# A change to a kernel

A Trainium2 kernel in raw Bass. Each change is traced through the code before it is run; then its result is given, and at the end why.

## The inputs

From the reference program:

~~~python
kernel_name = 'mk_vit_tower_postln_d1_tok_img768_r4_0e045a'
~~~

The reference program's inputs, by name, type and shape:

~~~text
x: float32 [64, 3, 224, 224]
L0_tok_W: float32 [192, 768]
L0_attn_log_slope: float32 [12]
L0_attn_Wq: float32 [192, 192]
L0_attn_Wk: float32 [192, 192]
L0_attn_Wv: float32 [192, 192]
L0_attn_Wo: float32 [192, 192]
L0_attn_Wg1: float32 [192, 16]
L0_attn_Wg2: float32 [16, 192]
L0_attn_ln_w: float32 [192]
L0_attn_ln_b: float32 [192]
L0_ffn_slots: float32 [64, 192]
L0_ffn_scale: float32 [64]
L0_ffn_fc1_weight: float32 [64, 192, 768]
L0_ffn_fc1_bias: float32 [64, 768]
L0_ffn_fc2_weight: float32 [64, 768, 192]
L0_ffn_fc2_bias: float32 [64, 192]
L0_ffn_norm_weight: float32 [192]
~~~

## The kernel

This version passes the check below. Parts that the changes do not touch are left out, as marked.

~~~python
from contextlib import ExitStack
import concourse.bass as bass
from concourse import mybir
F32 = mybir.dt.float32
F32R = mybir.dt.float32r
ALU = mybir.AluOpType
ACT = mybir.ActivationFunctionType
AX = mybir.AxisListType.X
NB, C_IN, IMG, PATCH = 64, 3, 224, 16
GRID = IMG // PATCH
TOK = GRID * GRID
T = TOK // 2
PT = 2 * TOK
NP = NB // 2
D = 192
KP = PATCH * PATCH * C_IN // 128
G = D // 2
# ... lines 18 to 23 stand in the diff
FJ = F // 128
NU = S // 2
RING = 6
# ... lines 27 to 34 stand in the diff
UH = HG // 2
# ... lines 36 to 42 stand in the diff
    y2_dram = nc.dram_tensor("y2_dram", [S, 2, NP, D], F32, kind="Internal").ap()
    y2_rows = y2_dram.rearrange("(u s) a p d -> u (s a p) d", s=2)
    out_v = out.rearrange("b t d -> (b t) d").rearrange("(p x m) d -> p m x d", x=4, m=T)
    with ExitStack() as ctx:
        def sb(name, shape):
            return ctx.enter_context(nc.sbuf_tensor(name, shape, F32))
# ... lines 49 to 55 stand in the diff
        assert region_at % 32 == 0, region_at
        fence = sb("fence", [128, REGION])
        def placer(at):
            at = [at]
            def place(name, shape, dtype=F32):
                size = 4
                for n in shape[1:]:
                    size *= n
                t = nc.alloc_sbuf_tensor_at(name, shape, dtype, offset=at[0])
                at[0] += -(-size // 32) * 32
                assert at[0] <= region_at + 4 * fence.shape[1], (name, at[0] - region_at)
                return t
            return place
        place = placer(region_at)
# ... lines 70 to 76 stand in the diff
        kh, kl = place("kh", [G, 2, PT], F32R), place("kl", [G, 2, PT], F32R)
        qT, ql = place("qT", [G, 2, PT]), place("ql", [G, 2, PT])
        qh = place("qh", [G, 2, PT], F32R)
        qmh, qml = place("qmh", [G, 2, HG, PT], F32R), place("qml", [G, 2, HG, PT], F32R)
        qd = place("qd", [G, 2, 2, T])
# ... lines 82 to 95 stand in the diff
        w1v, w2v = [], []
        for n in range(RING):
# ... lines 98 to 102 left out
        ybuf = place("ybuf", [G + 1, 2, 2, 2, NB])
        place = placer(region_at)
        y2r = place("y2r", [128, NP, D])
        place = placer(region_at + REST * 4 * (4 * F + 2 * FJ * D))
# ... lines 107 to 110 left out
        hb = sb("hb", [T, 4, D])
# ... lines 112 to 116 left out
        wo = sb("wo", [G, 2, D])
        slT = sb("slT", [G, 2, S])
        mask = sb("mask", [G, HG])
        slope, rslope = sb("slope", [T, H]), sb("rslope", [G, 2])
# ... lines 121 to 123 left out
        lnw, lnb, nw = sb("lnw", [T, D]), sb("lnb", [T, D]), sb("nw", [T, D])
        slst = sb("slst", [S, 4])
# ... lines 126 to 129 left out
        expo = sb("expo", [128, 4, 4])
        ve = sb("ve", [128, 3 + DEEP, 4])
        Ls, Es, Dn = sb("Ls", [128, TOK]), sb("Es", [128, TOK]), sb("Dn", [128, TOK])
        lmx, lneg, lsum, lrec = (sb(n, [128, 1]) for n in ("lmx", "lneg", "lsum", "lrec"))
        DT = sb("DT", [T, 2, 128])
        Lc, Ec, Cn = (sb(n, [T, 4, S]) for n in ("Lc", "Ec", "Cn"))
        cmx, csum, crec = (sb(n, [T, 4]) for n in ("cmx", "csum", "crec"))
        ysb = sb("ysb", [128, D])
        warm = sb("warm", [1, 2])
# ... lines 139 to 148 stand in the diff
        xh_rdy, xl_rdy = sem("xh_rdy"), sem("xl_rdy")
        hTh_rdy, hTl_rdy = sem("hTh_rdy"), sem("hTl_rdy")
        k_mm, k_sb = sem("k_mm"), sem("k_sb")
        kh_rdy, kl_rdy = sem("kh_rdy"), sem("kl_rdy")
# ... lines 153 to 161 stand in the diff
        pv_mm, og_sb = sem("pv_mm"), sem("og_sb")
        wo_mm = sem("wo_mm")
        mv1_rdy, rstd1_rdy = sem("mv1_rdy"), sem("rstd1_rdy")
        t1_rdy, t2_rdy = sem("t1_rdy"), sem("t2_rdy")
# ... lines 166 to 172 left out
        lg_mm, Ls_rdy, lmx_rdy, lneg_rdy = (sem(n) for n in ("lg_mm", "Ls_rdy", "lmx_rdy", "lneg_rdy"))
# ... lines 174 to 177 left out
        y_mm, y_sb, yT_mm, yT_sb = sem("y_mm"), sem("y_sb"), sem("yT_mm"), sem("yT_sb")
        cb_mm, cb_sb, comb_stored = sem("cb_mm"), sem("cb_sb"), sem("comb_stored")
        w_loaded = [sem(f"w_loaded{n}") for n in range(RING)]
        ybuf_rdy, fc1_mm, gelu_rdy = sem("ybuf_rdy"), sem("fc1_mm"), sem("gelu_rdy")
# ... lines 182 to 207 left out
        def phase3(eng, step):
            for n in range(DEEP):
                step(n, n, 0)
            with eng.Fori(1, NP // DEEP) as w:
                for n in range(DEEP):
                    step(DEEP * w + n, n, w)
        def at_start(w):
            return isinstance(w, int) and w == 0
# ... lines 216 to 230 stand in the diff
                sp.dma_start(w1v[n][0:G + 1], fc1[u]).then_inc(w_loaded[n], 16)
                sp.dma_start(w2v[n][:, :, :, :], fc2[u]).then_inc(w_loaded[n], 16)
            def store_h2(j):
                sp.wait_ge(h2_rdy, 4 * j + 4)
                sp.dma_start(h2_dram[j], h2[:, :, :]).then_inc(h2_stored, 16)
            def store_comb(j):
                sp.wait_ge(cb_sb, j + 1)
                sp.dma_start(comb_dram[j], cst[:, :]).then_inc(comb_stored, 16)
            def load_x(i):
                sp.wait_ge(xl_rdy, KP * i)
                sp.dma_start(x_sb[:, :, :], xT[i]).then_inc(x_loaded, 16)
# ... lines 242 to 254 left out
            sp.wait_ge(hT_mm, 2 * NP)
            load_weights(0, 0)
            sp.wait_ge(g_mm, 2 * NP)
            load_weights(1, 1)
            store_h2(NP - 2)
            sp.wait_ge(sc_mm, 4 * UNITS * NP)
            load_weights(2, 2)
            store_comb(NP - 3)
            sp.wait_ge(qd_rdy, 2 * NP)
# ... lines 264 to 266 left out
            sp.wait_ge(pv_mm, 4 * NP)
            sp.wait_ge(og_sb, 2 * NP)
# ... lines 269 to 271 left out
            def load_comb(p, n):
                sp.dma_start(cbuf[:, n], comb_dram[p]).then_inc(cbuf_loaded[n], 16)
            def load_h2(p, n):
                sp.dma_start(h2r[:, n], h2_dram[p]).then_inc(h2r_loaded[n], 16)
            def slot_step(u, n, more):
                sp.wait_ge(y2st_rdy, u + 1)
                sp.dma_start(y2_rows[u], y2st[:, n % 2, :]).then_inc(y2_stored[n % 2], 16)
# ... lines 279 to 285 left out
            sp.wait_ge(h2_stored, 16 * NP)
            sp.wait_ge(comb_stored, 16 * NP)
# ... lines 288 to 292 left out
            for par in range(2):
                sp.wait_ge(y2_stored[par], 16 * NU // 2)
            for n in range(DEEP):
                c = slice(n * NP // DEEP, (n + 1) * NP // DEEP)
                for a in range(2):
                    sp.dma_start(y2r[64 * a:64 * a + 64, c, :], y2_dram[:, a, c, :]).then_inc(y2r_loaded[n], 16)
            with sp.Fori(0, NP // DEEP - 1) as w:
                for n in range(DEEP):
                    p = DEEP * w + n
                    sp.wait_ge(cmb_mm, p + 1)
                    load_comb(p + DEEP, n)
                    sp.wait_ge(res_rdy, p + 1)
                    load_h2(p + DEEP, n)
            for n in range(DEEP):
                sp.wait_ge(out_stored[n], 16 * (NP // DEEP))
        @block.gpsimd
        def _(pool):
# ... lines 310 to 317 left out
            pool.wait_ge(ident_st, 1)
            pool.affine_select(out=ident[:, :], in_=ident[:, :], compare_op=ALU.not_equal, fill=1.0, base=0,
                               pattern=[[-1, 128]], channel_multiplier=1).then_inc(ident_st, 1)
            pool.wait_ge(mask_st, 1)
            pool.affine_select(out=mask[:, :], in_=mask[:, :], compare_op=ALU.is_ge, fill=0.0, base=0,
                               pattern=[[-HD, HG]], channel_multiplier=1).then_inc(mask_st, 1)
            pool.wait_ge(mask_st, 2)
            pool.affine_select(out=mask[:, :], in_=mask[:, :], compare_op=ALU.is_ge, fill=0.0, base=HD - 1,
# ... lines 326 to 345 stand in the diff
                if d and not a:
                    dispatch_shift(i - 2)
                if a:
                    pool.wait_ge(qh_rdy, i + 1)
                    pool.tensor_tensor(ql[:, :, :], qT[:, :, :], qh[:, :, :].bitcast(F32), ALU.subtract)\
                        .then_inc(ql_rdy, 1)
# ... lines 352 to 365 stand in the diff
                    dispatch_shift(i - 2)
                if d:
                    dispatch_weights(i - 2)
                if more:
                    split_x(i + 1, range(KP // 2, KP))
# ... lines 371 to 374 left out
            def first_norm(j):
                pool.wait_ge(mv1_rdy, 4 * j + 4)
                pool.tensor_tensor(ve[0:T, 0], mv1[:, :, 1], expo[0:T, 3], ALU.add).then_inc(ve1_rdy, 1)
                pool.wait_ge(ve1_rdy, j + 1)
                pool.tensor_tensor(rstd1[:, :], ve[0:T, 0], expo[0:T, 0], ALU.pow).then_inc(rstd1_rdy, 1)
            def second_norm(j):
                pool.wait_ge(mv2_rdy, 4 * j + 4)
                pool.tensor_tensor(ve[0:T, 1], mv2[:, :, 1], expo[0:T, 3], ALU.add).then_inc(ve2_rdy, 1)
                pool.wait_ge(ve2_rdy, j + 1)
                pool.tensor_tensor(rstd2[:, :], ve[0:T, 1], expo[0:T, 0], ALU.pow).then_inc(rstd2_rdy, 1)
                pool.wait_ge(rstd2_rdy, j + 1)
                pool.tensor_tensor(ms[:, :], mv2[:, :, 1], rstd2[:, :], ALU.mult).then_inc(ms_rdy, 1)
                pool.wait_ge(ms_rdy, 2 * j + 1)
                pool.tensor_tensor(ms[:, :], ms[:, :], rstd2[:, :], ALU.mult).then_inc(ms_rdy, 1)
                pool.wait_ge(ms_rdy, 2 * j + 2)
                pool.tensor_tensor(ve[0:T, 2], ms[:, :], expo[0:T, 3], ALU.add).then_inc(ve3_rdy, 1)
                pool.wait_ge(ve3_rdy, j + 1)
                pool.tensor_tensor(rr[:, :], ve[0:T, 2], expo[0:T, 0], ALU.pow).then_inc(rr_rdy, 1)
            def tokens(j):
                pool.wait_ge(nrm_rdy, j + 1)
                pool.tensor_tensor(invn[:, :], nrm[:, :], expo[0:T, 0], ALU.pow).then_inc(invn_rdy, 1)
# ... lines 396 to 399 left out
            def dispatch_shift(j):
                pool.wait_ge(lmx_rdy, j + 1)
                pool.tensor_tensor(lneg[:, :], lmx[:, :], expo[:, 2, 0:1], ALU.mult).then_inc(lneg_rdy, 1)
            def dispatch_weights(j):
                pool.wait_ge(lrec_rdy, j + 1)
                pool.tensor_tensor(Dn[:, :], Es[:, :], lrec[:, 0:1].to_broadcast([128, TOK]), ALU.mult).then_inc(Dn_rdy, 1)
            def combine_weights(j):
                pool.wait_ge(crec_rdy, j + 1)
                pool.tensor_tensor(Cn[:, :, :], Ec[:, :, :], crec[:, :].unsqueeze(2).to_broadcast([T, 4, S]),
# ... lines 409 to 420 stand in the diff
                pool.tensor_tensor(ve[0:T, 3 + n], mv3[:, n, :, 1], expo[0:T, 3], ALU.add).then_inc(ve4_rdy, 1)
                pool.wait_ge(ve4_rdy, p + 1)
                pool.tensor_tensor(rstd3[:, n], ve[0:T, 3 + n], expo[0:T, 0], ALU.pow).then_inc(rstd3_rdy, 1)
# ... lines 424 to 430 left out
            with pool.Fori(0, NP // DEEP - 1) as w:
# ... lines 432 to 435 left out
                    bias(p + DEEP, n)
            for n in range(DEEP):
# ... lines 438 to 444 stand in the diff
            act.activation(kdec[:, :], slope[:, :], ACT.Exp, scale=left[:, 0:1]).then_inc(tables, 1)
# ... lines 446 to 452 stand in the diff
                act.wait_ge(x_loaded, 16 * i + 16)
                c = slice(k * KP // 2, (k + 1) * KP // 2)
                act.activation(xh[:, c], x_sb[:, c], ACT.Copy).then_inc(xh_rdy, 1)
            for k in range(2):
                round_x(0, k)
            def step(i, a, c, d, d_before, more):
                if a:
                    act.wait_ge(hT_mm, 2 * i + 1)
                    act.activation(hT[:, 0], ps[0:G, 0, 0:PT], ACT.Copy).then_inc(hT_sb, 1)
                    act.wait_ge(hT_sb, 2 * i + 1)
                    act.activation(hTh[:, 0], hT[:, 0], ACT.Copy).then_inc(hTh_rdy, 1)
                if d:
                    act.wait_ge(tokT_mm, i - 1)
                    act.activation(tokT[:, :, :], ps[0:G, 5:7, 0:PT], ACT.Copy).then_inc(tokT_sb, 1)
                if a:
                    act.wait_ge(hT_mm, 2 * i + 2)
# ... lines 469 to 477 stand in the diff
                        act.wait_ge(q_mm, 2 * i + g + 1)
                        act.activation(qT[:, g], ps[0:G, g, 0:PT], ACT.Silu).then_inc(q_sb, 1)
                    act.wait_ge(q_sb, 2 * i + 2)
                    act.activation(qh[:, :, :], qT[:, :, :], ACT.Copy).then_inc(qh_rdy, 1)
                    for g in range(2):
                        act.wait_ge(k_mm, 2 * i + g + 1)
# ... lines 484 to 516 stand in the diff
                act.wait_ge(y_mm, j + 1)
                act.activation(ysb[:, :], ps[:, 7, 0:D], ACT.Copy).then_inc(y_sb, 1)
                if d_before:
                    act.wait_ge(comb_stored, 16 * j)
                act.wait_ge(cb_mm, j + 1)
                act.activation(cst[:, :], ps[:, 4, 0:TOK], ACT.Copy).then_inc(cb_sb, 1)
                act.wait_ge(yT_mm, j + 1)
                for k in range(2):
# ... lines 525 to 532 stand in the diff
            def slot_step(u, n, v):
                act.wait_ge(fc1_mm, u + 1)
# ... lines 535 to 537 left out
            def out_step(p, n, w):
# ... lines 539 to 542 left out
                for t in range(4):
                    act.activation(o_sb[:, n, t], res[:, n, t], ACT.Identity,
                                   bias=nb3[:, n, t:t + 1], scale=rstd3[:, n, t:t + 1]).then_inc(o_rdy, 1)
# ... lines 546 to 549 left out
        def _(dve):
            dve.memset(ident[:, :], 0.0).then_inc(ident_st, 1)
# ... lines 552 to 561 stand in the diff
            dve.wait_ge(sl_st, 3)
            dve.reciprocal(slst[:, 2:3], slst[:, 1:2]).then_inc(sl_st, 1)
# ... lines 564 to 581 stand in the diff
                dve.wait_ge(wo_mm, 2 * j + x + 1)
                for t in (2 * x, 2 * x + 1):
                    dve.bn_stats(st1[:, t, :], ps[0:T, 2 + x, (t % 2) * D:(t % 2) * D + D])
            def first_norm(j, d):
# ... lines 586 to 590 left out
                for t in range(4):
                    dve.wait_ge(mv1_rdy, 4 * j + t + 1)
                    dve.scalar_tensor_tensor(t2[0:T, t], ps[0:T, 2 + t // 2, (t % 2) * D:(t % 2) * D + D],
                                             mv1[:, t, 0:1], lnw[:, :], ALU.subtract, ALU.mult)\
                        .then_inc(t1_rdy, 1)
            def residual(j):
                dve.wait_ge(rstd1_rdy, j + 1)
                for t in range(4):
# ... lines 599 to 604 stand in the diff
                dve.drain()
                for t in range(4):
                    dve.bn_aggr(mv2[:, t, :], st2[:, t, :]).then_inc(mv2_rdy, 1)
            def second_norm(j):
                dve.wait_ge(mv2_rdy, 4 * j + 4)
                dve.wait_ge(rstd2_rdy, j + 1)
                if not (isinstance(j, int) and j == 0):
                    dve.wait_ge(h2_stored, 16 * j)
                for t in range(4):
                    dve.tensor_scalar(h2[0:T, t], t2[0:T, t], mv2[:, t, 0:1], rstd2[:, t:t + 1],
                                      ALU.subtract, ALU.mult).then_inc(h2_rdy, 1)
            def slot_tokens(j, d):
# ... lines 617 to 619 left out
                for t in range(4):
                    dve.wait_ge(h2_rdy, 4 * j + t + 1)
                    dve.scalar_tensor_tensor(xn[0:T, t], h2[0:T, t], rr[:, t:t + 1], nw[:, :],
                                             ALU.mult, ALU.mult).then_inc(xn_rdy, 1)
# ... lines 624 to 629 left out
                dve.tensor_scalar(nrm[:, :], ss[:, :], EPS * EPS, None, ALU.max).then_inc(nrm_rdy, 1)
            def decay(i, k, units=range(UNITS)):
# ... lines 632 to 634 left out
                for u in units:
                    h0 = UNIT[u][0]
                    dve.wait_ge(sc_mm, 4 * UNITS * i + UNITS * k + u + 1)
                    src = ps[0:T, 2 + (UNITS * k + u) % SC_BANKS, 0:UH * T].rearrange("p (h n) -> p h n", h=UH)
                    dst = p_sb[:, k % 2, u].rearrange("p (h n) -> p h n", h=UH)
                    dve.tensor_tensor(dst, src, dec[:, g * HG + h0:g * HG + h0 + UH], ALU.mult).then_inc(p_rdy, 1)
# ... lines 641 to 648 stand in the diff
                dve.scalar_tensor_tensor(og[:, g], gt[:, g], 1.0, ps[0:G, 5 + g, 0:PT],
                                         ALU.add, ALU.mult).then_inc(og_sb, 1)
            def maxima(j):
                dve.wait_ge(Ls_rdy, j + 1)
                dve.reduce_max(lmx[:, :], Ls[:, :], AX).then_inc(lmx_rdy, 1)
                dve.wait_ge(lt_mm, j + 1)
                lt = ps[0:T, 0, 0:256].rearrange("p (x s) -> p x s", s=S)
                dve.reduce_max(cmx[:, :], lt, AX).then_inc(cmx_rdy, 1)
                dve.wait_ge(cmx_rdy, j + 1)
                dve.tensor_tensor(Lc[:, :, :], lt, cmx[:, :].unsqueeze(2).to_broadcast([T, 4, S]),
                                  ALU.subtract).then_inc(Lc_rdy, 1)
# ... lines 660 to 666 left out
            def step(i, a, c, d, d_before, more):
# ... lines 668 to 670 left out
                for g in range(2):
                    if c and g == 0:
                        statistics(i - 1, 0)
                    if a:
                        dve.wait_ge(hTh_rdy, 2 * i + g + 1)
                        dve.tensor_tensor(hTl[:, g], hT[:, g], hTh[:, g].bitcast(F32), ALU.subtract)\
                            .then_inc(hTl_rdy, 1)
                if c:
                    statistics(i - 1, 1)
# ... lines 680 to 689 stand in the diff
                                          ps[0:T, 5 + x, 0:2 * D].rearrange("p (t d) -> p t d", t=2),
                                          lnb[:, :].unsqueeze(1).to_broadcast([T, 2, D]), ALU.add)\
# ... lines 692 to 705 stand in the diff
                                      ps[0:G, 6, 0:4 * G].rearrange("p (x h d) -> p x h d", x=4, h=HG),
                                      mask[:, :].unsqueeze(1).unsqueeze(3).to_broadcast([G, 4, HG, HD]),
                                      ALU.mult).then_inc(s_sb, 1)
# ... lines 709 to 715 left out
                if c:
                    second_norm(i - 1)
# ... lines 718 to 721 left out
                    slot_tokens(i - 1, d)
# ... lines 723 to 728 stand in the diff
                dve.tensor_copy(hgT[:, :, :].rearrange("p (x j) b -> p x (j b)", x=2), ps[:, 2:4, 0:FH])\
# ... lines 730 to 735 left out
            def out_step(p, n, w):
# ... lines 737 to 750 left out
                if not (at_start(w) and n == 0):
                    shift(p - 1, (n - 1) % DEEP)
            def shift(p, n):
                dve.wait_ge(rstd3_rdy, p + 1)
                dve.scalar_tensor_tensor(nb3[:, n], mv3[:, n, :, 0], -1.0, rstd3[:, n],
                                         ALU.mult, ALU.mult).then_inc(nb3_rdy, 1)
            phase3(dve, out_step)
# ... lines 758 to 788 stand in the diff
                    for k in range(2):
                        mm = pe.matmul(ps[0:T, 2 + x, (t % 2) * D:(t % 2) * D + D],
                                       og[0:G, k, t * T:(t + 1) * T], wo[0:G, k], start=(k == 0), stop=(k == 1))
                mm.then_inc(wo_mm, 1)
            def embed(i, g, c):
                if c:
                    pe.wait_ge(g_sb, 2 * i - 1 + g)
                for k in range(KP):
                    if g == 0:
                        pe.wait_ge(xl_rdy, KP * i + k + 1)
                    c = slice(g * G, (g + 1) * G)
                    mm = product(ps[0:G, g, 0:PT], wh[:, k, c], wl[:, k, c], xh[:, k], xl[:, k],
                                 k == 0, k == KP - 1)
                mm.then_inc(hT_mm, 1)
            def scores(i, k, c):
                g, a = ORDER[k]
# ... lines 805 to 810 stand in the diff
                        pe.wait_ge(p_rdy, 4 * UNITS * i + unit - SC_BANKS + 1)
# ... lines 812 to 816 left out
                    n = slice(a * TOK + mt * T, a * TOK + mt * T + T)
                    h = slice(h0, h0 + UH)
                    product(ps[0:T, 2 + unit % SC_BANKS, 0:UH * T].rearrange("p (h n) -> p h n", h=UH),
# ... lines 820 to 825 stand in the diff
                        mm = pe.transpose(ps[0:T, 5, a * D + g * G:a * D + (g + 1) * G],
                                          kT[:, g, a * TOK:a * TOK + T], ident[0:G, 0:G])
# ... lines 828 to 857 left out
            def slot_inputs_turned(j):
# ... lines 859 to 861 left out
                mm.then_inc(yT_mm, 1)
# ... lines 863 to 874 left out
            def logits(j):
# ... lines 876 to 880 left out
                mm.then_inc(lg_mm, 1)
            def logits_turned(j):
                pe.wait_ge(Ls_rdy, j + 1)
# ... lines 884 to 898 left out
            def step(i, a, c, d, d_before, more):
# ... lines 900 to 913 left out
                if a:
# ... lines 915 to 917 left out
                    for t in range(4):
                        for k in range(2):
                            mm = pe.transpose(ps[0:T, 5 + t // 2, (t % 2) * D + k * G:(t % 2) * D + (k + 1) * G],
# ... lines 921 to 934 stand in the diff
                            mm = pe.matmul(ps[0:T, 4 + 3 * (t // 2), (t % 2) * D:(t % 2) * D + D],
# ... lines 936 to 944 stand in the diff
                if d:
                    if a:
                        pe.wait_ge(v_sb, 2 * i + 2)
                    else:
# ... lines 949 to 954 stand in the diff
                    logits_turned(i - 2)
# ... lines 956 to 968 left out
                if d:
                    if not a:
                        pe.wait_ge(cb_sb, i - 2)
                    combine_turned(i - 2)
# ... lines 973 to 978 stand in the diff
                    pe.wait_ge(y2st_rdy, u - 1)
# ... lines 980 to 984 left out
            def slot_step(u, n, v):
                start = isinstance(u, int) and u == 0
                pe.wait_ge(w_loaded[n], 32 * v + 32)
                pe.wait_ge(ybuf_rdy, u + 1)
# ... lines 989 to 1009 left out
            def out_step(p, n, w):
                pe.wait_ge(cbuf_loaded[n], 16 * w + 16)
                pe.wait_ge(y2b_rdy, p + 1)
                if not at_start(w):
                    pe.wait_ge(res_rdy, p + 1 - DEEP)
                for t in range(4):
                    a, k = t // 2, t % 2
                    mm = pe.matmul(ps[0:T, 2 * n + a, k * D:(k + 1) * D],
                                   cbuf[64 * a:64 * a + 64, n, k * T:(k + 1) * T],
# ... lines 1019 to 1025 stand in the diff
    from concourse.bass_utils import run_bass_kernel_spmd
    g = {k: np.asarray(v) for k, v in inputs.items()}
    x = g["x"].reshape(NP, 2, C_IN, GRID, PATCH, GRID, PATCH).transpose(0, 4, 6, 2, 1, 3, 5)
# ... lines 1029 to 1038 stand in the diff
        "ln_w": g["L0_attn_ln_w"],
        "ln_b": g["L0_attn_ln_b"],
        "slots": g["L0_ffn_slots"],
        "scale": g["L0_ffn_scale"].reshape(S, 1),
        "fc1": np.concatenate([
            g["L0_ffn_fc1_weight"].reshape(NU, 2, 2, G, F).transpose(0, 3, 1, 2, 4),
            np.stack([np.zeros((NU, 1, 2, F), np.float32), g["L0_ffn_fc1_bias"].reshape(NU, 1, 2, F)], axis=3),
# ... lines 1046 to 1059 left out
~~~

## The check

Each version is built for the chip and then run in the instruction-level simulator with its race detector on. The run must end, and the outputs must be finite and agree with the reference within bounds. A version can fail by a data race, a semaphore race, a deadlock, NaN or inf, wrong values, a read of memory that it has not written, or a refusal by the build. The simulator fills memory that was never written with NaN and refuses most reads of bytes that still belong to an earlier tile.

## Change 1, to the kernel above

~~~diff
--- before.py
+++ after.py
@@ -18,6 +18,9 @@
 H = 12
 HD = D // H
 HG = H // 2
+RANK = 16
+ZL, ZT = 32, 64
+ZK = ZT + RANK
 S = 64
 F = 768
 FH = F // 2
@@ -27,8 +30,8 @@
 TURNS, REST = NU // RING, NU % RING
 assert RING % 2 == 0 and REST % 2 == 0
 DEEP = 4
-REGION = 35640
-QM_AT = 4 * (3 * KP * PT + 2 * KP * D + 6 * 2 * D + 9 * 2 * PT)
+REGION = 36240
+QM_AT = 4 * (3 * KP * PT + 2 * KP * D + 2 * 2 * (2 * D + RANK) + 9 * 2 * PT)
 BANK = 512
 EPS = 1e-5
 ORDER = [(0, 0), (0, 1), (1, 0), (1, 1)]
@@ -36,7 +39,7 @@
 UNIT = [(0, 0), (UH, 0), (0, 1), (UH, 1)]
 UNITS = len(UNIT)
 SC_BANKS = 3
-def vit_tower(nc, xT, W, Wqk, Wv, Wo, Wg1T, Wg2, log_slope, row_slope, ln_w, ln_b, slots, scale, fc1, fc2, fc2b,
+def vit_tower(nc, xT, W, Wq, Wk, Wv, Wo, Wg1, Wg2, log_slope, row_slope, ln_w, ln_b, slots, scale, fc1, fc2, fc2b,
               norm_w, out):
     h2_dram = nc.dram_tensor("h2_dram", [NP, T, 4, D], F32, kind="Internal").ap()
     comb_dram = nc.dram_tensor("comb_dram", [NP, 128, TOK], F32, kind="Internal").ap()
@@ -49,7 +52,7 @@
         def sem(name):
             return ctx.enter_context(nc.semaphore(name))
         ps = ctx.enter_context(nc.psum_tensor("ps", [128, 8, BANK], F32))
-        yT = sb("yT", [G + 1, 2, S, NB])
+        yT = sb("yT", [G, 2, S, NB])
         ident = sb("ident", [128, 128])
         b2 = sb("b2", [128, D])
         region_at = nc.sbuf_base
@@ -70,7 +73,8 @@
         x_sb = place("x_sb", [128, KP, PT])
         xh, xl = place("xh", [128, KP, PT], F32R), place("xl", [128, KP, PT], F32R)
         wh, wl = place("wh", [128, KP, D], F32R), place("wl", [128, KP, D], F32R)
-        pjh, pjl = place("pjh", [G, 3, 2, D], F32R), place("pjl", [G, 3, 2, D], F32R)
+        wqh, wql = place("wqh", [G, 2, D + RANK], F32R), place("wql", [G, 2, D + RANK], F32R)
+        wkh, wkl = place("wkh", [G, 2, D], F32R), place("wkl", [G, 2, D], F32R)
         hT = place("hT", [G, 2, PT])
         hTh, hTl = place("hTh", [G, 2, PT], F32R), place("hTl", [G, 2, PT], F32R)
         kT = place("kT", [G, 2, PT])
@@ -82,14 +86,14 @@
         vpad = place("vpad", [T, 4, H * 32])
         dec = place("dec", [T, H, T])
         gt = place("gt", [G, 2, PT])
+        zt, zs, gw = place("zt", [RANK, PT]), place("zs", [ZK, PT], F32R), place("gw", [ZK, D], F32R)
         kts = place("kts", [T, 2, D])
         state = place("state", [G, 4, G])
         wv = place("wv", [G, 2, D])
         p_sb = place("p_sb", [T, 2, UNITS, UH * T])
         place = placer(region_at + QM_AT)
         wst = place("wst", [128, KP, D])
-        pst = place("pst", [G, 3, 2, D])
-        wg1, wg2 = place("wg1", [16, D]), place("wg2", [16, D])
+        wqst, wkst, gst = place("wqst", [G, 2, D + RANK]), place("wkst", [G, 2, D]), place("gst", [ZK, D])
         sl, slq = place("sl", [S, D]), place("slq", [S, D])
         dist, steps = place("dist", [T, T]), place("steps", [G, T])
         place = placer(region_at)
@@ -139,10 +143,11 @@
         cst = sb("cst", [128, TOK])
         st3, mv3 = sb("st3", [T, DEEP, 4, 6]), sb("mv3", [T, DEEP, 4, 2])
         rstd3, nb3 = sb("rstd3", [T, DEEP, 4]), sb("nb3", [T, DEEP, 4])
+        first_loaded, gst_zeroed = sem("first_loaded"), sem("gst_zeroed")
         loaded, ident_st, mask_st, dist_st = sem("loaded"), sem("ident_st"), sem("mask_st"), sem("dist_st")
         expo_st = sem("expo_st")
         zeroed, dec_exp, dec_rdy = sem("zeroed"), sem("dec_exp"), sem("dec_rdy")
-        wg_mm, wg_sb, wo_halved = sem("wg_mm"), sem("wg_sb"), sem("wo_halved")
+        wo_halved, ones_rdy = sem("wo_halved"), sem("ones_rdy")
         sl_st, slT_mm, slT_sb = sem("sl_st"), sem("slT_mm"), sem("slT_sb")
         x_loaded = sem("x_loaded")
         hT_mm, hT_sb = sem("hT_mm"), sem("hT_sb")
@@ -153,9 +158,11 @@
         qh_rdy, ql_rdy, qd_rdy = sem("qh_rdy"), sem("ql_rdy"), sem("qd_rdy")
         kt_mm, kts_rdy, s_mm, s_sb = sem("kt_mm"), sem("kts_rdy"), sem("s_mm"), sem("s_sb")
         w_split, tables = sem("w_split"), sem("tables")
+        z_sb, zh_rdy, zl_rdy = sem("z_sb"), sem("zh_rdy"), sem("zl_rdy")
         g_mm, g_sb = sem("g_mm"), sem("g_sb")
         q_mm, q_sb = sem("q_mm"), sem("q_sb")
-        qmh_rdy, qml_rdy = sem("qmh_rdy"), sem("qml_rdy")
+        qmh_rdy, qmh0_rdy = sem("qmh_rdy"), sem("qmh0_rdy")
+        qml_rdy, qml1_rdy = sem("qml_rdy"), sem("qml1_rdy")
         v_mm, v_sb = sem("v_mm"), sem("v_sb")
         ht_mm, hb_sb = sem("ht_mm"), sem("hb_sb")
         sc_mm, p_rdy = sem("sc_mm"), sem("p_rdy")
@@ -216,15 +223,19 @@
         block = ctx.enter_context(nc.Block())
         @block.sync
         def _(sp):
+            first = [(slope[:, :], log_slope.partition_broadcast(T)), (rslope[:, :], row_slope), (wst[:, :, :], W)]
+            assert len(first) == N_FIRST
             loads = [
-                (wst[:, :, :], W), (pst[:, 0:2], Wqk), (wv[:, :, :], Wv), (wo[:, :, :], Wo), (wg1[:, :], Wg1T),
-                (wg2[:, :], Wg2), (slope[:, :], log_slope.partition_broadcast(T)), (rslope[:, :], row_slope),
-                (lnw[:, :], ln_w.partition_broadcast(T)), (lnb[:, :], ln_b.partition_broadcast(T)),
+                (wqst[:, :, 0:D], Wq), (wqst[:, :, D:D + RANK], Wg1), (wkst[:, :, :], Wk), (wv[:, :, :], Wv),
+                (lnb[:, :], ln_b.partition_broadcast(T)), (wo[:, :, :], Wo), (lnw[:, :], ln_w.partition_broadcast(T)),
                 (nw[:, :], norm_w.partition_broadcast(T)), (sl[:, :], slots), (slst[:, 3:4], scale),
                 (b2[0:S, :], fc2b), (b2[S:128, :], fc2b),
-            ]
+            ] + [(gst[r:r + RANK, :], Wg2) for r in (0, ZL, ZT)]
             assert len(loads) == N_LOADS
+            for dst, src in first:
+                sp.dma_start(dst, src).then_inc(first_loaded, 16)
             sp.dma_start(x_sb[:, :, :], xT[0]).then_inc(x_loaded, 16)
+            sp.wait_ge(gst_zeroed, 1)
             for dst, src in loads:
                 sp.dma_start(dst, src).then_inc(loaded, 16)
             def load_weights(u, n):
@@ -326,20 +337,20 @@
                                pattern=[[HD, HG]], channel_multiplier=-1).then_inc(mask_st, 1)
             pool.wait_ge(dist_st, 3)
             pool.tensor_scalar(dist[:, :], dist[:, :], 0.0, None, ALU.max).then_inc(dist_st, 1)
-            pool.wait_ge(sl_st, 1)
-            pool.wait_ge(expo_st, 4)
-            pool.tensor_tensor(slst[:, 1:2], slst[:, 0:1], expo[0:S, 1, 0:1], ALU.pow).then_inc(sl_st, 1)
-            pool.wait_ge(sl_st, 2)
-            pool.tensor_scalar(slst[:, 1:2], slst[:, 1:2], EPS, None, ALU.max).then_inc(sl_st, 1)
-            pool.wait_ge(dec_exp, H)
-            pool.affine_select(out=dec[:, :, :], in_=dec[:, :, :], compare_op=ALU.is_ge, fill=0.0, base=0,
-                               pattern=[[0, H], [1, T]], channel_multiplier=-1).then_inc(dec_rdy, 1)
             def split_x(i, chunks):
                 for k in chunks:
                     pool.wait_ge(xh_rdy, 2 * i + k // (KP // 2) + 1)
                     pool.tensor_tensor(xl[:, k], x_sb[:, k], xh[:, k].bitcast(F32), ALU.subtract)\
                         .then_inc(xl_rdy, 1)
             split_x(0, range(KP))
+            pool.wait_ge(dec_exp, H)
+            pool.affine_select(out=dec[:, :, :], in_=dec[:, :, :], compare_op=ALU.is_ge, fill=0.0, base=0,
+                               pattern=[[0, H], [1, T]], channel_multiplier=-1).then_inc(dec_rdy, 1)
+            pool.wait_ge(sl_st, 1)
+            pool.wait_ge(expo_st, 4)
+            pool.tensor_tensor(slst[:, 1:2], slst[:, 0:1], expo[0:S, 1, 0:1], ALU.pow).then_inc(sl_st, 1)
+            pool.wait_ge(sl_st, 2)
+            pool.tensor_scalar(slst[:, 1:2], slst[:, 1:2], EPS, None, ALU.max).then_inc(sl_st, 1)
             def step(i, a, c, d, d_before, more):
                 if c:
                     first_norm(i - 1)
@@ -352,14 +363,22 @@
                     pool.wait_ge(kh_rdy, i + 1)
                     pool.tensor_tensor(kl[:, :, :], kT[:, :, :], kh[:, :, :].bitcast(F32), ALU.subtract)\
                         .then_inc(kl_rdy, 1)
-                if c:
-                    second_norm(i - 1)
-                if a:
+                    pool.wait_ge(ql_rdy, i + 1)
+                    for m in range(UH, HG):
+                        pool.tensor_tensor(qml[:, 1, m], ql[:, 1], mask[:, m:m + 1].to_broadcast([G, PT]), ALU.mult)\
+                            .then_inc(qml1_rdy, 1)
+                    pool.wait_ge(qml1_rdy, (HG - UH) * (i + 1))
+                    pool.wait_ge(zh_rdy, 2 * i + 1)
+                    pool.tensor_tensor(zs[ZL:ZL + RANK, :], zt[:, :], zs[0:RANK, :].bitcast(F32), ALU.subtract)\
+                        .then_inc(zl_rdy, 1)
+                    pool.wait_ge(zl_rdy, i + 1)
                     for g in range(2):
                         pool.wait_ge(q_sb, 2 * i + g + 1)
                         pool.tensor_tensor(qd[:, g], qT[:, g].rearrange("p (a c m) -> p a c m", a=2, c=2)[:, :, 1],
                                            qdec[:, g].unsqueeze(1).to_broadcast([G, 2, T]), ALU.mult)\
                             .then_inc(qd_rdy, 1)
+                if c:
+                    second_norm(i - 1)
                 if more:
                     split_x(i + 1, range(KP // 2))
                 if d and a:
@@ -409,12 +428,11 @@
                                    ALU.mult).then_inc(Cn_rdy, 1)
             phase1(pool, step)
             pool.wait_ge(yT_sb, 2 * NP)
-            pool.wait_ge(zeroed, 3)
             def slot_step(u, n, v):
                 if not (isinstance(u, int) and u < 2):
                     pool.wait_ge(fc1_mm, u - 1)
                 src = yT[:, :, :, :].rearrange("p k (u s) b -> p k u s b", s=2)
-                pool.tensor_copy(ybuf[:, n % 2], src[:, :, u]).then_inc(ybuf_rdy, 1)
+                pool.tensor_copy(ybuf[0:G, n % 2], src[:, :, u]).then_inc(ybuf_rdy, 1)
             phase2(pool, slot_step)
             def out_rstd(p, n):
                 pool.wait_ge(mv3_rdy, 4 * p + 4)
@@ -438,7 +456,7 @@
                 out_rstd(NP - DEEP + n, n)
         @block.scalar
         def _(act):
-            act.wait_ge(loaded, 16 * N_LOADS)
+            act.wait_ge(first_loaded, 16 * N_FIRST)
             act.wait_ge(dist_st, 4)
             for h in range(H):
                 act.activation(dec[:, h, :], dist[:, :], ACT.Exp, scale=slope[:, h:h + 1]).then_inc(dec_exp, 1)
@@ -446,7 +464,7 @@
             for g in range(2):
                 act.activation(qdec[:, g], steps[:, :], ACT.Exp, scale=rslope[:, g:g + 1]).then_inc(tables, 1)
             act.wait_ge(mask_st, 3)
-            act.wait_ge(zeroed, 3)
+            act.wait_ge(zeroed, 2)
             def use_table(func):
                 act.activation(warm[:, 1:2], warm[:, 0:1], func)
             def round_x(i, k):
@@ -469,9 +487,6 @@
                     act.activation(hT[:, 1], ps[0:G, 1, 0:PT], ACT.Copy).then_inc(hT_sb, 1)
                     act.wait_ge(hT_sb, 2 * i + 2)
                     act.activation(hTh[:, 1], hT[:, 1], ACT.Copy).then_inc(hTh_rdy, 1)
-                if more:
-                    round_x(i + 1, 0)
-                if a:
                     use_table(ACT.Silu)
                 if a:
                     for g in range(2):
@@ -484,33 +499,42 @@
                         act.activation(kT[:, g], ps[0:G, g, 0:PT], ACT.Silu).then_inc(k_sb, 1)
                     act.wait_ge(k_sb, 2 * i + 2)
                     act.activation(kh[:, :, :], kT[:, :, :], ACT.Copy).then_inc(kh_rdy, 1)
-                    masked_queries(i, 0)
+                    masked_queries(0, range(UH, HG))
                     for g in range(2):
                         act.wait_ge(v_mm, 2 * i + g + 1)
                         dst = vpad[:, 2 * g:2 * g + 2].rearrange("p t (j q d) -> p (t j) q d", q=4, d=HD)
                         src = ps[0:T, 4 + 3 * g, 0:2 * D].rearrange("p (j q d) -> p j q d", q=2, d=HD)
                         act.activation(dst[:, :, 0:4:3, :], src, ACT.Silu).then_inc(v_sb, 1)
+                    act.wait_ge(z_sb, i + 1)
+                    for row in (0, ZT):
+                        act.activation(zs[row:row + RANK, :], zt[:, :], ACT.Copy).then_inc(zh_rdy, 1)
+                    masked_queries(1, range(HG))
+                if d:
+                    act.wait_ge(lg_mm, i - 1)
+                    act.activation(Ls[:, :], ps[:, 7, 0:TOK], ACT.Copy).then_inc(Ls_rdy, 1)
+                if a:
                     if c:
                         act.wait_ge(og_sb, 2 * i)
                     for g in range(2):
                         act.wait_ge(g_mm, 2 * i + g + 1)
                         act.activation(gt[:, g], ps[0:G, g, 0:PT], ACT.Tanh, scale=0.5).then_inc(g_sb, 1)
-                    masked_queries(i, 1)
-                if d:
-                    act.wait_ge(lg_mm, i - 1)
-                    act.activation(Ls[:, :], ps[:, 7, 0:TOK], ACT.Copy).then_inc(Ls_rdy, 1)
+                if more:
+                    round_x(i + 1, 0)
+                if d:
+                    use_table(ACT.Exp)
+                    exponentials(i - 2)
                 if more:
                     round_x(i + 1, 1)
                 if d:
-                    use_table(ACT.Exp)
                     dispatch(i - 2, d_before)
-            def dispatch(j, d_before):
+            def exponentials(j):
                 act.wait_ge(lneg_rdy, j + 1)
                 act.wait_ge(Ls_rdy, j + 1)
                 act.activation(Es[:, :], Ls[:, :], ACT.Exp, bias=lneg[:, 0:1], accum_out=lsum[:, 0:1])\
                     .then_inc(Es_rdy, 1)
                 act.wait_ge(Lc_rdy, j + 1)
                 act.activation(Ec[:, :, :], Lc[:, :, :], ACT.Exp).then_inc(Ec_rdy, 1)
+            def dispatch(j, d_before):
                 act.wait_ge(dt_mm, j + 1)
                 act.activation(DT[:, :, :], ps[0:T, 1, 0:256].rearrange("p (c s) -> p c s", c=2),
                                ACT.Copy).then_inc(DT_sb, 1)
@@ -525,8 +549,8 @@
                     dst = yT[0:G, k].rearrange("x s (a p) -> x a s p", a=2)[:, :, :, j]
                     src = ps[0:G, 7, 128 * k:128 * k + 128].rearrange("x (a s) -> x a s", a=2)
                     act.activation(dst, src, ACT.Copy).then_inc(yT_sb, 1)
-            def masked_queries(i, g):
-                for m in range(HG):
+            def masked_queries(g, heads):
+                for m in heads:
                     last = act.activation(qmh[:, g, m], qT[:, g], ACT.Identity, scale=mask[:, m:m + 1])
                 last.then_inc(qmh_rdy, 1)
             phase1(act, step)
@@ -552,10 +576,24 @@
             dve.memset(mask[:, :], 1.0).then_inc(mask_st, 1)
             for n, e in enumerate((-0.5, 0.5, -1.0, EPS)):
                 dve.memset(expo[:, n], e).then_inc(expo_st, 1)
+            dve.memset(gst[:, :], 0.0).then_inc(gst_zeroed, 1)
             dve.memset(warm[:, :], 0.0).then_inc(zeroed, 1)
             dve.memset(vpad[:, :, :], 0.0).then_inc(zeroed, 1)
-            dve.memset(yT[G:G + 1, :, :, :], 1.0).then_inc(zeroed, 1)
+            dve.wait_ge(zeroed, 2)
+            dve.tensor_copy(zs[:, :].rearrange("p (a n) -> p a n", a=2), vpad[0:ZK, 0:2, 0:TOK]).then_inc(zeroed, 1)
+            dve.wait_ge(first_loaded, 16 * N_FIRST)
+            dve.tensor_copy(wh[:, :, :], wst[:, :, :]).then_inc(w_split, 1)
+            dve.wait_ge(w_split, 1)
+            dve.tensor_tensor(wl[:, :, :], wst[:, :, :], wh[:, :, :].bitcast(F32), ALU.subtract).then_inc(w_split, 1)
             dve.wait_ge(loaded, 16 * N_LOADS)
+            dve.tensor_copy(wqh[:, :, :], wqst[:, :, :]).then_inc(w_split, 1)
+            dve.tensor_copy(wkh[:, :, :], wkst[:, :, :]).then_inc(w_split, 1)
+            dve.tensor_copy(gw[:, :], gst[:, :]).then_inc(w_split, 1)
+            dve.wait_ge(w_split, 5)
+            dve.tensor_tensor(wql[:, :, :], wqst[:, :, :], wqh[:, :, :].bitcast(F32), ALU.subtract).then_inc(w_split, 1)
+            dve.tensor_tensor(wkl[:, :, :], wkst[:, :, :], wkh[:, :, :].bitcast(F32), ALU.subtract).then_inc(w_split, 1)
+            low = slice(ZT, ZK)
+            dve.tensor_tensor(gw[low, :], gst[low, :], gw[low, :].bitcast(F32), ALU.subtract).then_inc(w_split, 1)
             dve.tensor_scalar(wo[0:G], wo[0:G], 0.5, None, ALU.mult).then_inc(wo_halved, 1)
             dve.tensor_tensor_reduce(out=slq[:, :], in0=sl[:, :], in1=sl[:, :], scale=1.0, scalar=0.0,
                                      op0=ALU.mult, op1=ALU.add, accum_out=slst[:, 0:1]).then_inc(sl_st, 1)
@@ -564,18 +602,10 @@
             dve.wait_ge(sl_st, 4)
             dve.tensor_scalar(slq[:, :], sl[:, :], slst[:, 2:3], slst[:, 3:4], ALU.mult, ALU.mult)\
                 .then_inc(sl_st, 1)
-            dve.wait_ge(wg_mm, 1)
-            dve.tensor_copy(pst[:, 2], ps[0:G, 0, 0:2 * D].rearrange("p (k d) -> p k d", k=2)).then_inc(wg_sb, 1)
-            dve.wait_ge(wg_sb, 1)
-            dve.tensor_copy(wh[:, :, :], wst[:, :, :]).then_inc(w_split, 1)
-            dve.tensor_copy(pjh[:, :, :, :], pst[:, :, :, :]).then_inc(w_split, 1)
-            dve.wait_ge(w_split, 2)
-            dve.tensor_tensor(wl[:, :, :], wst[:, :, :], wh[:, :, :].bitcast(F32), ALU.subtract).then_inc(w_split, 1)
-            dve.tensor_tensor(pjl[:, :, :, :], pst[:, :, :, :], pjh[:, :, :, :].bitcast(F32), ALU.subtract)\
-                .then_inc(w_split, 1)
             dve.wait_ge(slT_mm, 1)
-            dve.tensor_copy(slT[:, :, :], ps[0:G, 1, 0:2 * S].rearrange("p (k s) -> p k s", k=2))\
+            dve.tensor_copy(slT[:, :, :], ps[0:G, 7, 0:2 * S].rearrange("p (k s) -> p k s", k=2))\
                 .then_inc(slT_sb, 1)
+            dve.wait_ge(mask_st, 3)
             dve.wait_ge(dec_rdy, 1)
             dve.wait_ge(tables, 3)
             def statistics(j, x):
@@ -599,6 +629,7 @@
                     dve.wait_ge(t1_rdy, 4 * j + t + 1)
                     dve.scalar_tensor_tensor(t2[0:T, t], t2[0:T, t], rstd1[:, t:t + 1], hb[0:T, t],
                                              ALU.mult, ALU.add).then_inc(t2_rdy, 1)
+            def residual_statistics(j):
                 for t in range(4):
                     dve.wait_ge(t2_rdy, 4 * j + t + 1)
                     dve.bn_stats(st2[:, t, :], t2[0:T, t])
@@ -641,8 +672,7 @@
             def masked_queries(g, heads):
                 for m in heads:
                     last = dve.tensor_scalar(qml[:, g, m], ql[:, g], mask[:, m:m + 1], None, ALU.mult)
-                if HG - 1 in heads:
-                    last.then_inc(qml_rdy, 1)
+                last.then_inc(qml_rdy, 1)
             def gated(i, g):
                 dve.wait_ge(pv_mm, 4 * i + 2 * g + 2)
                 dve.wait_ge(g_sb, 2 * i + g + 1)
@@ -680,10 +710,18 @@
                     first_norm(i - 1, d)
                     if not a:
                         maxima(i - 2)
-                    residual(i - 1)
-                    if not a:
+                        residual(i - 1)
+                        residual_statistics(i - 1)
                         sums(i - 2)
                 if a:
+                    dve.wait_ge(q_mm, 2 * i + 2)
+                    dve.tensor_copy(zt[:, :], ps[G:G + RANK, 1, 0:PT]).then_inc(z_sb, 1)
+                    dve.wait_ge(qh_rdy, i + 1)
+                    for m in range(UH):
+                        last = dve.tensor_scalar(qmh[:, 0, m], qh[:, 0].bitcast(F32), mask[:, m:m + 1], None, ALU.mult)
+                    last.then_inc(qmh0_rdy, 1)
+                    if c:
+                        residual(i - 1)
                     for x in range(2):
                         dve.wait_ge(ht_mm, 2 * i + x + 1)
                         dve.tensor_tensor(hb[:, 2 * x:2 * x + 2],
@@ -692,14 +730,15 @@
                             .then_inc(hb_sb, 1)
                     dve.wait_ge(ql_rdy, i + 1)
                     masked_queries(0, range(HG))
-                    masked_queries(1, range(UH))
                     dve.wait_ge(kt_mm, i + 1)
                     dve.tensor_tensor(kts[:, :, :].rearrange("p a (h d) -> p a h d", h=H),
                                       ps[0:T, 5, 0:2 * D].rearrange("p (a h d) -> p a h d", a=2, h=H),
                                       kdec[:, :].unsqueeze(1).unsqueeze(3).to_broadcast([T, 2, H, HD]),
                                       ALU.mult).then_inc(kts_rdy, 1)
+                    masked_queries(1, range(UH))
                     decay(i, 0)
-                    masked_queries(1, range(UH, HG))
+                    if c:
+                        residual_statistics(i - 1)
                     decay(i, 1, range(2))
                     dve.wait_ge(s_mm, i + 1)
                     dve.tensor_tensor(state[:, :, :].rearrange("p x (h d) -> p x h d", h=HG),
@@ -723,6 +762,8 @@
                 if a:
                     gated(i, 1)
             phase1(dve, step)
+            dve.wait_ge(yT_mm, NP)
+            dve.memset(ybuf[G:G + 1, :, :, :, :], 1.0).then_inc(ones_rdy, 1)
             def slot_step(u, n, v):
                 par = n % 2
                 dve.wait_ge(tr_mm, u + 1)
@@ -758,31 +799,31 @@
             shift(NP - 1, DEEP - 1)
         @block.tensor
         def _(pe):
-            pe.wait_ge(loaded, 16 * N_LOADS)
-            pe.wait_ge(ident_st, 2)
-            for k in range(2):
-                mm = pe.matmul(ps[0:G, 0, k * D:(k + 1) * D], wg1[:, k * G:(k + 1) * G], wg2[:, :],
-                               start=True, stop=True)
-            mm.then_inc(wg_mm, 1)
-            pe.wait_ge(sl_st, 5)
-            for k in range(2):
-                mm = pe.transpose(ps[0:G, 1, k * S:(k + 1) * S], slq[:, k * G:(k + 1) * G], ident[0:S, 0:S])
-            mm.then_inc(slT_mm, 1)
-            pe.wait_ge(wg_sb, 1)
-            pe.wait_ge(w_split, 4)
-            pe.wait_ge(slT_sb, 1)
-            pe.wait_ge(wo_halved, 1)
+            pe.wait_ge(w_split, 2)
             def product(out, hi, lo, x_hi, x_lo, start, stop):
                 pe.matmul(out, hi, x_lo, start=start, stop=False)
                 pe.matmul(out, lo, x_hi, start=False, stop=False)
                 return pe.matmul(out, hi, x_hi, start=False, stop=stop)
-            def project(i, g, n, done):
+            def project(i, g, hi, lo, done, more=0):
                 for k in range(2):
                     pe.wait_ge(hTl_rdy, 2 * i + k + 1)
-                    c = slice(g * G, (g + 1) * G)
-                    mm = product(ps[0:G, g, 0:PT], pjh[:, n, k, c], pjl[:, n, k, c], hTh[:, k], hTl[:, k],
+                    c = slice(g * G, (g + 1) * G + more)
+                    mm = product(ps[0:G + more, g, 0:PT], hi[:, k, c], lo[:, k, c], hTh[:, k], hTl[:, k],
                                  k == 0, k == 1)
                 mm.then_inc(done, 1)
+            def gate(i):
+                pe.wait_ge(k_sb, 2 * i + 2)
+                pe.wait_ge(zh_rdy, 2 * i + 2)
+                pe.wait_ge(zl_rdy, i + 1)
+                for g in range(2):
+                    pe.matmul(ps[0:G, g, 0:PT], gw[:, g * G:(g + 1) * G], zs[:, :], start=True, stop=True)\
+                        .then_inc(g_mm, 1)
+            def slots_turned():
+                pe.wait_ge(ident_st, 2)
+                pe.wait_ge(sl_st, 5)
+                for k in range(2):
+                    mm = pe.transpose(ps[0:G, 7, k * S:(k + 1) * S], slq[:, k * G:(k + 1) * G], ident[0:S, 0:S])
+                mm.then_inc(slT_mm, 1)
             def project_out(j, x):
                 pe.wait_ge(og_sb, 2 * j + 2)
                 for t in (2 * x, 2 * x + 1):
@@ -805,6 +846,10 @@
                 pe.wait_ge(kl_rdy, i + 1)
                 pe.wait_ge(qmh_rdy, 2 * i + g + 1)
                 pe.wait_ge(qml_rdy, 2 * i + g + 1)
+                if g == 0:
+                    pe.wait_ge(qmh0_rdy, i + 1)
+                else:
+                    pe.wait_ge(qml1_rdy, (HG - UH) * (i + 1))
                 for u, (h0, mt) in enumerate(UNIT):
                     unit = UNITS * k + u
                     if unit >= SC_BANKS:
@@ -820,6 +865,7 @@
                             kh[:, g, n], kl[:, g, n], qmh[:, g, h, n], qml[:, g, h, n],
                             True, True).then_inc(sc_mm, 1)
             def keys_turned(i):
+                pe.wait_ge(k_sb, 2 * i + 2)
                 pe.wait_ge(hb_sb, 2 * i + 2)
                 for a in range(2):
                     for g in range(2):
@@ -921,14 +967,23 @@
                                               hT[:, k, t * T:(t + 1) * T], ident[0:G, 0:G])
                         if t % 2:
                             mm.then_inc(ht_mm, 1)
-                    for g in range(2):
-                        project(i, g, 0, q_mm)
+                    if at_start(i):
+                        pe.wait_ge(loaded, 16 * N_LOADS)
+                        pe.wait_ge(w_split, 8)
+                        pe.wait_ge(wo_halved, 1)
+                        slots_turned()
+                    project(i, 0, wqh, wql, q_mm)
+                    project(i, 1, wqh, wql, q_mm, more=RANK)
                     for g in range(2):
                         pe.wait_ge(q_sb, 2 * i + g + 1)
-                        project(i, g, 1, k_mm)
+                        if g == 1:
+                            pe.wait_ge(z_sb, i + 1)
+                        project(i, g, wkh, wkl, k_mm)
                     for t in range(4):
                         if t == 0 and d_before:
                             pe.wait_ge(cb_sb, i - 2)
+                        if t == 2 and at_start(i):
+                            pe.wait_ge(slT_sb, 1)
                         if t == 2 and d_before:
                             pe.wait_ge(yT_sb, 2 * i - 4)
                         for k in range(2):
@@ -936,9 +991,6 @@
                                            hT[:, k, t * T:(t + 1) * T], wv[:, k], start=(k == 0), stop=(k == 1))
                         if t % 2:
                             mm.then_inc(v_mm, 1)
-                    for g in range(2):
-                        pe.wait_ge(k_sb, 2 * i + g + 1)
-                        project(i, g, 2, g_mm)
                     keys_turned(i)
                     scores(i, 0, c)
                     states(i)
@@ -949,6 +1001,7 @@
                         pe.wait_ge(yT_sb, 2 * i - 4)
                     logits(i - 2)
                 if a:
+                    gate(i)
                     scores(i, 1, c)
                     pe.wait_ge(g_sb, 2 * i + 2)
                 if d:
@@ -973,6 +1026,7 @@
                     slot_inputs_turned(i - 2)
             phase1(pe, step)
             pe.wait_ge(cb_sb, NP)
+            pe.wait_ge(ones_rdy, 1)
             def fc2_pair(u, n):
                 pe.wait_ge(hgT_rdy, u + 1)
                 if not (isinstance(u, int) and u < 2):
@@ -1019,7 +1073,7 @@
                                    y2b[64 * a:64 * a + 64, n, :], start=True, stop=True)
                 mm.then_inc(cmb_mm, 1)
             phase3(pe, out_step)
-N_LOADS = 15
+N_FIRST, N_LOADS = 3, 15
 def kernel(**inputs):
     import numpy as np
     import concourse.bacc as bacc
@@ -1029,10 +1083,11 @@
     arrays = {
         "xT": x.reshape(NP, KP, 128, PT).transpose(0, 2, 1, 3),
         "W": g["L0_tok_W"].T.reshape(KP, 128, D).transpose(1, 0, 2),
-        "Wqk": np.stack([g[f"L0_attn_W{n}"].reshape(2, G, D) for n in "qk"]).transpose(2, 0, 1, 3),
+        "Wq": g["L0_attn_Wq"].reshape(2, G, D).transpose(1, 0, 2),
+        "Wk": g["L0_attn_Wk"].reshape(2, G, D).transpose(1, 0, 2),
         "Wv": g["L0_attn_Wv"].reshape(2, G, D).transpose(1, 0, 2),
         "Wo": g["L0_attn_Wo"].reshape(2, G, D).transpose(1, 0, 2),
-        "Wg1T": g["L0_attn_Wg1"].T,
+        "Wg1": g["L0_attn_Wg1"].reshape(2, G, RANK).transpose(1, 0, 2),
         "Wg2": g["L0_attn_Wg2"],
         "log_slope": g["L0_attn_log_slope"],
         "row_slope": np.repeat(g["L0_attn_log_slope"], HD).reshape(2, G).T,
~~~

### Trace

1. Hunks in diff order.
   - Constants: RANK, ZL, ZT, ZK=80, REGION 36240, new QM_AT.
   - Signature: Wq, Wk and Wg1 replace Wqk and Wg1T. `yT` has G rows.
   - Placement: wqh/wql/wkh/wkl replace pjh/pjl; new zt, zs, gw, wqst, wkst, gst.
   - Semaphores: first_loaded, gst_zeroed, ones_rdy, z_sb, zh_rdy, zl_rdy, qmh0_rdy and qml1_rdy added; wg_mm and wg_sb removed.
   - SP: split loads.
   - Pool: start order, a third of qml, zl, `second_norm` later, ybuf rows 0:G.
   - ACT: fewer masked heads, zh, order of Ls, gt and round_x.
   - DVE: splits, zs zeroing, zt from bank 1, qmh part, residual in two halves, ones row.
   - PE: late setup, `more=RANK`, `gate`, bank 7 for the slots.
   - Host arrays.

2. Load counts. `loads` holds 12 printed pairs plus 3 gst pairs = 15; `first` holds 3. ACT waits for 48, and DVE and PE wait for 240. ACT reads slope and rslope, both in `first`. `Wg1` as [2,G,16] transposed to [G,2,16] fits `wqst[:, :, D:D+RANK]`. The argument order matches the dictionary order.

3. Region bytes.
   - x_sb/xh/xl 28224, wh/wl 9216, projections 2·1664+2·1536=6400, nine of 3136 = 28224. The sum is 72064, which equals QM_AT.
   - qmh+qml reach 109696, qd 111264, vpad 117408, dec 122112, gt 125248, zt 126816, zs 128384, gw 129152, kts 130688, state 132224, wv 133760, p_sb 143168. The limit is 144960, so it fits.
   - SBUF as a whole grows by 2400 bytes; the total cannot be formed because several `sb` lines are left out.

4. Staging over qmh. From offset 0: wst to 4608, wqst 6272, wkst 7808, gst 8576, sl 9344, slq 10112, dist 10528, steps 10944. ACT writes qmh[0,3..5] (4704 to 9408), touching wqst, wkst, gst, sl and 64 bytes of slq. Is every reader done? ACT first passes `act.wait_ge(q_mm, ...)`. PE issues q after `pe.wait_ge(w_split, 8)` and after the slq transposes, and matmuls complete in order. DVE's heads 0..2 follow its own reads and that same q_mm. dist and steps are read by ACT before ACT writes qmh[1], and that same q_mm shows those reads complete, through `dec_exp` and `tables`. Closed.

5. Weight ring over phase 1. A slot is 4·(3072+2304)=21504 bytes; the placement loop is left out, and sequential slots are taken from the REST offset.
   - Slot 0 (to 21504) covers x data, free at hT_mm 2NP.
   - Slot 1 (to 43008) covers wh/wl and part of the q/k weights; g_mm 2NP follows them on PE.
   - Slot 2 (43008 to 64512) is new trouble: qT now starts at 62656, where it used to start at 65472. `load_weights(2, 2)` waits for `sc_mm`, while Pool's qd also reads qT.

6. Can that load beat the qd read? The overlap is all of qT[:,0] and columns 0..71 of qT[:,1]. qd g=1 reads columns 98 and up, starting at byte 64224+392=64616, outside the slot. qd g=0 overlaps. The last score unit, 15, needs `p_rdy` 16i+13, the first unit of decay k=3. That decay reuses `p_sb[:, 1]`, so it must follow pv of k=1, a g=0 product that uses qd[:,0]. The waits in `decay` and the pv body are left out, but the two-slot p_sb and qd's use force them. The other qT readers feed ql, qh and qmh, which scores wait for. No printed line shows a race.

7. Later slots. Slot 5 ends at 129024, over zt, zs and most of gw; all are finished at the last gate, before pv_mm 4NP. ybuf (136704 to 138752, after hg, hgT and y2st) overlies p_sb. DVE's ones row on partition 96 overlies p_sb row 96; `dve.wait_ge(yT_mm, NP)` follows the last values on PE. Pool fills rows 0:G after yT_sb 2NP. PE waits for ones_rdy and ybuf_rdy. The row is complete.

8. Gate operands. gst rows outside the three DMAs are zero through gst_zeroed before the loads. gw rows 0, 32 and 64 become high, high, low; w_split counts 1, 2, then 3, 4, 5, then 6, 7, 8 on DVE in order. zs is zeroed from `vpad[0:ZK, 0:2, 0:TOK]`, 2·196=392 columns, after zeroed 2. Rows 0 and 64 get high z, row 32 gets z minus high. The product is zh·gh + zl·gh + zh·gl. `gate` waits for zh_rdy 2i+2 and zl_rdy i+1. All 80 rows are written.

9. z extraction. `c` for g=1 is 96:208, giving M=112 and rows 96..111 of bank 1. DVE reads these rows (quadrant 3) while ACT may read rows 0..95 (quadrants 0 to 2) of the same bank. The Trainium skill's PSUM page says different quadrants of one bank may be accessed together and gives clean runs. PE waits for z_sb and q_sb before k overwrites bank 1. The start flag clears four quadrants, covering the z rows. Start partitions 96, 0, 32 and 64 are quadrant starts. Pool's zl goes from partition 0 to 32; no stated rule forbids a moved output start, though this is the least documented operand.

10. Ident before its wait. In step 0 the ht transposes read ident, while `pe.wait_ge(ident_st, 2)` is now in `slots_turned`, after them. Embed first waits on `xl_rdy`, raised by Pool split_x instructions queued after the ident select. The GPSIMD page makes an instruction complete when all eight cores are done, each taking instructions in sequence, so the later xl completion covers ident. Closed.

11. Start-up cycle? DVE waits slT_mm before its step 0. PE reaches slots_turned after embed and ht, which need w_split 2, xl and hT_sb, none of them later DVE work. It then needs sl_st 5; Pool gives 2 and 3 after split_x(0) and dec_exp, both fed by ACT. Bank 7 is next written by v at t=2, after slT_sb. `at_start` needs an integer 0; phase1's body is left out, and its peeled first step is assumed from the flags.

12. Middle step, i=5.
   - Pool: ql, kl, qml1 to 18, zl 6, qd 12, then `second_norm(4)` waits for mv2 from DVE after decay(5,0). That needs scores(5,0): kl, qmh_rdy 11, qmh0 6, qml 11. None needs the later Pool work.
   - ACT: Ls needs logits(3), issued after states; gt needs gate, issued next. PE's g_sb 12 then opens logits_turned, so Lc arrives. Pool's dispatch_shift follows split_x on round_x(6,0), which ACT issues before exponentials. round_x(6,1) precedes dispatch. No cycle.
   - scores g=1 waits qmh_rdy 12, qml_rdy 12, qml1 18; DVE adds two qml increments per step and ACT two qmh.

13. Rewrites in the next step. zs, zt, qd, qml and qmh of i+1 are all written behind q_mm or q_sb of i+1, which PE issues after every reader of i. `residual(i-1)` reads hb before hb(i) is written. The last step with c true, where a is false, runs residual, residual_statistics, then sums, and Pool shifts before second_norm. Closed.

14. Weighing. No printed fault was found. The riskiest new access is the slot 2 weight load over qT, closed by `sc_mm` reaching back through p_rdy and p_sb reuse, and by byte 64616 lying past 64512. Next come the shared bank 1 read, closed by quadrants, and Pool's shifted output. The forecast is a pass.

Verdict before the run: it passes the check (chance of passing: 80 in 100).

### Result

The version failed with a data race.

~~~text
RaceCondition: Single-core race (core 0)
WRITE(hb) without proper synchronization with prior op READ(hb) which is DVE instruction #80, but this WRITE is only synchronized with DVE instructions through #75.
Prior Instruction I-1678 : DVE TensorScalarPtr wait:S[t1_rdy]>=1 out=[dt.float32@t2_set:[[768, 98], [1, 192]]] in=[dt.float32@t2_set:[[768, 98], [1, 192]], dt.float32@rstd1_set:[[4, 98], [1, 1]], dt.float32@hb_set:[[768, 98], [1, 192]]] op0=AluOpType.mult reverse0=False op1=AluOpType.add reverse1=False apply_transpose=False is_tensor_scalar_addr=False is_scalar_tensor_tensor=True is_tensor_tensor_scan=False negate_second_output=False  update:S[t2_rdy]++1
Current Instruction I-1686 : DVE TensorTensor wait:S[ht_mm]>=3 out=[dt.float32@hb_set:[[768, 98], [1, 384]]] in=[dt.float32@ps_set+2560:[[4096, 98], [1, 384]], dt.float32@lnb_set:[[192, 98], [0, 2], [1, 192]]] op=AluOpType.add  update:S[hb_sb]++1
~~~

## Trying a fix

The message names a write-after-read of `hb` inside DVE: instruction #80, the t = 0 sum of `residual(0)` waiting for `t1_rdy` 1, reads `hb`, and the step 1 write for x = 0, waiting for `ht_mm` 3, is ordered only through #75. Previously `residual` also held the `bn_stats` loop, whose `t2_rdy` waits covered the sums before `hb` was rewritten. Change 1 moved that loop to `residual_statistics`, called after `decay(i, 0)`. Program order stayed, but trace step 13 took it for completion; `ht_mm` carries nothing about those sums. A repair must wait for the sums' completion: the write of x replaces t = 2x and 2x + 1, so `t2_rdy` must reach 4(i - 1) + 2x + 2. Waiting there keeps the statistics late. No other printed path has this slip: with `a` false `hb` is not rewritten.

~~~diff
--- before.py
+++ after.py
@@ -724,4 +724,6 @@
                         residual(i - 1)
                     for x in range(2):
+                        if c:
+                            dve.wait_ge(t2_rdy, 4 * i + 2 * x - 2)
                         dve.wait_ge(ht_mm, 2 * i + x + 1)
                         dve.tensor_tensor(hb[:, 2 * x:2 * x + 2],
~~~

At i = 1 the waits are for 2 and 4, exactly the sums that read each half of `hb`; later steps add 4. The increments come from earlier DVE instructions, so no cycle arises, and `c` skips step 0. No bytes or semaphores are added. The remaining risk is a second fault behind this one: the slot 2 weight load over `qT`, or an ordering in left-out lines that also leaned on the moved statistics. A pass is likelier. Chance of passing: 80 in 100.

The patched version passed the check.

The pass confirms that completion waits on `t2_rdy` remove the reported race and that no second fault lay behind it in the check; the patched version was not run on a chip. The patch cures the ordering fault: the wait for each x counts just the sums up to the last one whose `hb` slice the write replaces. `residual_statistics` stays after `decay(i, 0)`, so no part of the change is given up.

## Why change 1 failed

By the message's rule, DVE program order alone does not order a write after an earlier DVE read; the reader's completion must be waited for. The loop that stood inside `residual` supplied that. A chip would likely not be harmed: the Trainium skill's PSUM page calls the VectorE queue strict FIFO, and at least one DVE instruction lies between each read of `hb` and its overwrite.

The trace in hindsight. Step 13 went wrong where it closed the place with "`residual(i-1)` reads hb before hb(i) is written": that is issue order, and no completion wait was looked for.

The printed diff showed the gap. `def residual_statistics(j):` takes the `t2_rdy` waits out of `residual`, and `dve.wait_ge(ht_mm, 2 * i + x + 1)` is the wait printed between the call and the write. Step 1 noted "residual in two halves", but no later step followed the waits that moved.

Step 14 ranked the slot 2 load over `qT` as the riskiest access; the message does not concern it, and the patched version passed with that load unchanged. The region sum of step 3 and the load counts of step 2 hold. Step 1 miscounts one item: Pool's heads `range(UH, HG)` of g=1 are 3 of the 12 head slices of `qml`, a quarter and not a third; no later step rests on it.

To carry over. When a split or move takes same-engine semaphore waits away from a block, check every later write to the buffers that the block reads, and every later access to those that it writes, for a wait or an explicit drain that implies, directly or through another engine, that the block's accesses are complete. In raw Bass under this race detector, DVE issue order does not close a write-after-read.
